# A change to a kernel

A Trainium2 kernel in raw Bass. Each change is traced through the code before it is run; then its result is given, and at the end why.

## The inputs

From the reference program:

~~~python
kernel_name = 'mk_cond_resid_d4_seqx_r2_8e56ab'
~~~

The reference program's inputs, by name, type and shape:

~~~text
x: float32 [2, 2048, 512]
cond_1024: float32 [2, 512]
L0_cond_W1: float32 [512, 512]
L0_cond_b1: float32 [512]
L0_cond_W2: float32 [512, 512]
L0_cond_b2: float32 [512]
L1_cond_Wx: float32 [512, 512]
L1_cond_Wh: float32 [512, 512]
L1_cond_b: float32 [512]
L2_cond_W_router: float32 [8, 1024]
L2_cond_router_bias: float32 [8]
L2_cond_s_w1: float32 [2, 1024, 512]
L2_cond_s_w3: float32 [2, 1024, 512]
L2_cond_s_w2: float32 [2, 512, 1024]
L2_cond_r_w1: float32 [8, 512, 512]
L2_cond_r_w2: float32 [8, 512, 512]
L3_cond_W: float32 [512, 1024]
L3_cond_b: float32 [512]
L3_cond_alpha: float32 [512]
~~~

## The kernel

This version passes the check below. Parts that the changes do not touch are left out, as marked.

~~~python
from contextlib import ExitStack
import numpy as np
import concourse.bass as bass
from concourse import mybir
ALU = mybir.AluOpType
ACT = mybir.ActivationFunctionType
AX = mybir.AxisListType
F32 = mybir.dt.float32
F32R = mybir.dt.float32r
F16 = mybir.dt.float16
I32 = mybir.dt.int32
P = 128
BATCH, TIME, D = 2, 2048, 512
KD = D // P
SEGS = 32
STEPS = TIME // SEGS
LANES = SEGS * BATCH
TOKENS = BATCH * TIME
CHUNK_STEPS = 4
CW = CHUNK_STEPS * LANES
CHUNKS = TOKENS // CW
TOL = 2.0 ** -19
ROUND_BLOCK = 4
EXPERTS = 8
SHARED_UNITS = 8
GW = 512
HALVES = 2
HTOK = TOKENS // HALVES
GROUPS = HTOK // GW
HCHUNKS = CHUNKS // HALVES
def wait_alone(eng, semaphore, value, least):
    if not isinstance(value, int):
# ... lines 33 to 131 stand in the diff
                for s in (hi_ready, lo_ready, h32_ready, hd_ready):
# ... lines 133 to 355 stand in the diff
    with ExitStack() as ctx:
        sb = lambda n, s, d=F32: ctx.enter_context(nc.sbuf_tensor(f"route_{n}", s, d))
        sem = lambda n: ctx.enter_context(nc.semaphore(f"route_{n}"))
        xb = [sb(f"x{i}", [P, KD, CW]) for i in range(NB)]
        w = sb("w", [P, KD, EXPERTS])
        bias = sb("bias", [P, EXPERTS])
        rank = sb("rank", [P, EXPERTS])
        logit = sb("logit", [EXPERTS, TOKENS])
        gt = sb("gt", [EXPERTS, TOKENS])
        T3 = [P, TILES, EXPERTS]
        s, sel, eq, key, one1, both, t1, g = (sb(n, T3) for n in ("s", "sel", "eq", "key", "one1", "both", "t1", "g"))
        top, den, ok, rec = (sb(n, [P, TILES]) for n in ("top", "den", "ok", "rec"))
        pl = [ctx.enter_context(nc.psum_tensor(f"route_pl{i}", [P, 512], F32)) for i in range(2)]
        pt = ctx.enter_context(nc.psum_tensor("route_pt", T3, F32))
        pg = ctx.enter_context(nc.psum_tensor("route_pg", [P, TOKENS // 2], F32))
        const_in, x_loaded = sem("const_in"), [sem(f"x_loaded{i}") for i in range(NB)]
        lmm, lcopy, tdone, sdone, chain, gmm, gcopy, out_done = (sem(n) for n in (
            "lmm", "lcopy", "tdone", "sdone", "chain", "gmm", "gcopy", "out_done"))
        CHAIN = 23
        block = ctx.enter_context(nc.Block())
        @block.sync
        def _(sp):
            sp.dma_start(w[:], src["router_x"]).then_inc(const_in, 16)
            sp.dma_start(bias[:], src["router_bias"].partition_broadcast(P)).then_inc(const_in, 16)
            sp.dma_start(rank[:], src["rank"]).then_inc(const_in, 16)
            for i in range(NB):
                sp.dma_start(xb[i][:], x_in[i]).then_inc(x_loaded[i], 16)
            with sp.Fori(1, CHUNKS // NB) as it:
                for i in range(NB):
                    sp.wait_ge(lmm, it * NB + i - NB + 1)
                    sp.dma_start(xb[i][:], x_in[bass.ds(it * NB + i, 1)].rearrange("o p k n -> p (o k) n")).then_inc(x_loaded[i], 16)
            sp.wait_ge(gcopy, 2)
            sp.dma_start(gates_t, gt[:]).then_inc(out_done, 16)
            sp.wait_ge(out_done, 16)
        @block.tensor
        def _(pe):
            pe.wait_ge(const_in, 48)
            with pe.Fori(0, CHUNKS // NB) as it:
                for i in range(NB):
                    pe.wait_ge(x_loaded[i], (it + 1) * 16)
                    pe.wait_ge(lcopy, it * NB + i + 1)
                    for k in range(KD):
                        mm = nc.tensor.matmul(pl[i % 2][0:EXPERTS, 0:CW], w[:, k, :], xb[i][:, k, :], start=(k == 0), stop=(k == KD - 1))
                    mm.then_inc(lmm, 1)
            pe.wait_ge(lcopy, CHUNKS + 2)
            for t in range(TILES):
                mm = nc.tensor.matmul(pt[:, t, :], logit[:, t * P:(t + 1) * P], ident[0:EXPERTS, 0:EXPERTS], start=True, stop=True)
            mm.then_inc(tdone, 1)
            pe.wait_ge(chain, CHAIN)
            for half in range(2):
                pe.wait_ge(gcopy, half)
                for t in range(TILES // 2):
                    mm = nc.tensor.matmul(pg[0:EXPERTS, t * P:(t + 1) * P], g[:, half * (TILES // 2) + t, :], ident[:], start=True, stop=True)
                mm.then_inc(gmm, 1)
        @block.scalar
        def _(act):
            act.wait_ge(tdone, 1)
            nc.scalar.activation(s[:], pt[:], ACT.Sigmoid).then_inc(sdone, 1)
        @block.vector
        def _(dve):
# ... lines 416 to 424 left out
            def link(ins):
                done[0] += 1
                ins.then_inc(chain, 1)
                dve.wait_ge(chain, done[0])
# ... lines 429 to 456 left out
def experts(nc, src, x_in, x_out, gates_t):
    with ExitStack() as ctx:
        sb = lambda n, s, d=F32: ctx.enter_context(nc.sbuf_tensor(f"moe_{n}", s, d))
        sem = lambda n: ctx.enter_context(nc.semaphore(f"moe_{n}"))
# ... lines 461 to 463 left out
        b_hi, b_lo = [sb(f"b_hi{i}", W4, F32R) for i in range(2)], [sb(f"b_lo{i}", W4, F32R) for i in range(2)]
        x_hi, x_lo = sb("x_hi", [P, HCHUNKS, KD, CW], F32R), sb("x_lo", [P, HCHUNKS, KD, CW], F32R)
        acc = sb("acc", [P, HCHUNKS, KD, CW])
        h_hi, h_lo = sb("h_hi", [P, 6, GW], F32R), sb("h_lo", [P, 6, GW], F32R)
# ... lines 468 to 470 left out
        p1 = [ctx.enter_context(nc.psum_tensor(f"moe_p1_{i}", [P, GW], F32)) for i in range(4)]
        p2 = [ctx.enter_context(nc.psum_tensor(f"moe_p2_{i}", [P, GW], F32)) for i in range(4)]
        stage_in, stage_hi, stage_free = sem("stage_in"), sem("stage_hi"), sem("stage_free")
        a_ready, b_ready, unit_done = sem("a_ready"), sem("b_ready"), sem("unit_done")
        x_loaded = [sem("x_loaded0"), sem("x_loaded1")]
        xh_ready, xl_ready, stored = sem("xh_ready"), sem("xl_ready"), sem("stored")
# ... lines 477 to 487 left out
            def _(sp):
                for s in (*emptied, *h_ready, *used, added, stage_free):
                    sp.sem_inc(s, 1)
                sp.sem_inc(unit_done, 2)
# ... lines 492 to 503 left out
        with nc.Block() as block:
            @block.sync
            def _(sp):
                with sp.Fori(0, HALVES) as hf:
                    for routed in KINDS:
                        with sp.Fori(0, 8) as u:
                            v = hf * UNITS + (8 if routed else 0) + u
                            sp.wait_ge(stage_free, v * 2 + 1)
                            sp.dma_start(stage[:], src["routed_a" if routed else "shared_a"][bass.ds(u, 1)].rearrange("o p k n -> p (o k) n")).then_inc(stage_in, 16)
                            sp.wait_ge(stage_free, v * 2 + 2)
                            sp.dma_start(stage[:, 0:tiles(routed)], src["routed_b" if routed else "shared_b"][bass.ds(u, 1)].rearrange("o p k n -> p (o k) n")).then_inc(stage_in, 16)
# ... lines 515 to 618 left out
            def _(dve):
                def item(hf, routed, it, j):
                    v, n, r, use = numbers(hf, routed, it, j)
                    nt = tiles(routed)
                    def low(m):
                        dve.wait_ge(hh_ready[m], use(m) + 1)
                        nc.vector.tensor_tensor(h_lo[:, slot(j, m), :], hb[m % 2][:], h_hi[:, slot(j, m), :].bitcast(F32), ALU.subtract).then_inc(hl_ready[m], 1)
                    for m in range(nt):
                        if not routed:
                            dve.wait_ge(curve_ready[m], hf * 32 + it * 8 + j + 1)
                            dve.wait_ge(filled[m], n + 1)
                            nc.vector.scalar_tensor_tensor(hb[m % 2][:], curve[m % 2][:], 0.125, p1[m][:], ALU.mult, ALU.mult).then_inc(emptied[m], 1)
# ... lines 631 to 633 left out
                        if routed:
                            if m == 0:
                                dve.wait_ge(gates_in[j % 2], (hf * 16 + it * 4 + j // 2 + 1) * 16)
                            nc.vector.tensor_tensor(hb[m % 2][:], curve[m % 2][:], gb[j % 2][:], ALU.mult).then_inc(h_ready[m], 1)
                        else:
                            dve.wait_ge(filled[m + 2], n + 1)
                            nc.vector.tensor_tensor(hb[m % 2][:], hb[m % 2][:], p1[m + 2][:], ALU.mult).then_inc(emptied[m + 2], 1)
                    low(nt - 1)
                def add(hf, routed, it, j):
                    v, n, r, use = numbers(hf, routed, it, j)
                    g = j % GROUPS
                    dve.wait_ge(used[1], n + 2)
                    for m in range(4):
                        a = acc[:, 2 * g:2 * g + 2, m, :]
                        ins = nc.vector.tensor_tensor(a, a, p2[m][:].rearrange("p (c n) -> p c n", c=2), ALU.add)
                        if m == 0 and g == GROUPS - 1:
                            ins.then_inc(unit_done, 1)
                    ins.then_inc(added, 1)
                with dve.Fori(0, HALVES) as hf:
                    for c in range(HCHUNKS):
                        dve.wait_ge(xh_ready, hf * HCHUNKS + c + 1)
                        nc.vector.tensor_tensor(x_lo[:, c], acc[:, c], x_hi[:, c].bitcast(F32), ALU.subtract).then_inc(xl_ready, 1)
                    for routed in KINDS:
                        with dve.Fori(0, ITER) as it:
                            for j in range(8):
                                item(hf, routed, it, j)
                                if j:
                                    add(hf, routed, it, j - 1)
                            add(hf, routed, it, 7)
def build(nc, src, out, x2, x3, gates_t):
# ... lines 664 to 686 stand in the diff
        return np.ascontiguousarray(w.reshape(-1, P, w.shape[-1]).transpose(1, 0, 2))
    def column(v):
        return np.ascontiguousarray(v.reshape(KD, P).T)
    x = a["x"].reshape(BATCH, SEGS, CHUNKS, CHUNK_STEPS, KD, P).transpose(2, 5, 4, 3, 1, 0).reshape(CHUNKS, P, KD, CW)
    w3 = a["L3_cond_W"]
    wr = a["L2_cond_W_router"]
    q = D // 2
    s1, s3 = (a[f"L2_cond_s_{n}"].reshape(SHARED_UNITS, q, D).transpose(0, 2, 1) for n in ("w1", "w3"))
    sa = np.concatenate([s1, s3], axis=2)
    s2 = a["L2_cond_s_w2"].transpose(0, 2, 1).reshape(SHARED_UNITS, q, D)
    cut = lambda w: np.ascontiguousarray(w.reshape(w.shape[0], -1, P, w.shape[-1]).transpose(0, 2, 1, 3))
    return {
        "x": np.ascontiguousarray(x),
        "cond": np.ascontiguousarray(a["cond_1024"].T.reshape(KD, P, BATCH).transpose(1, 0, 2)),
        "w1": rows(a["L0_cond_W1"].T), "b1": column(a["L0_cond_b1"]),
        "w2": rows(a["L0_cond_W2"].T), "b2": column(a["L0_cond_b2"]),
# ... lines 703 to 714 left out
def declare(nc, arrays):
    from concourse import mybir as _mybir
    src = {n: nc.dram_tensor(f"in_{n}", a.shape, _mybir.dt.from_np(a.dtype), kind="ExternalInput").ap() for n, a in arrays.items()}
    shape = (CHUNKS, P, KD, CW)
    out = nc.dram_tensor("out_0", shape, F32, kind="ExternalOutput").ap()
    x2 = nc.dram_tensor("x2", shape, F32, kind="Internal").ap()
    x3 = nc.dram_tensor("x3", shape, F32, kind="Internal").ap()
# ... lines 722 to 731 left out
~~~

## The check

Each version is built for the chip and then run in the instruction-level simulator with its race detector on. The run must end, and the outputs must be finite and agree with the reference within bounds. A version can fail by a data race, a semaphore race, a deadlock, NaN or inf, wrong values, a read of memory that it has not written, or a refusal by the build. The simulator fills memory that was never written with NaN and refuses most reads of bytes that still belong to an earlier tile.

## Change 1, to the kernel above

~~~diff
--- before.py
+++ after.py
@@ -33,99 +33,88 @@
         eng.compute_val(value)
     eng.wait_ge(semaphore, least)
     eng.wait_ge(semaphore, value)
-def load_x(sp, xs, x_in, x_loaded):
-    with sp.Fori(0, CHUNKS) as c:
-        sp.dma_start(xs[:, bass.ds(c, 1)], x_in[bass.ds(c, 1)].rearrange("o p k n -> p o k n")).then_inc(x_loaded, 16)
-def setup_gate(nc, src, gate2, cond, lt, early):
-    with ExitStack() as ctx:
-        sb = lambda n, s, d=F32: ctx.enter_context(nc.sbuf_tensor(n, s, d))
-        sem = lambda n: ctx.enter_context(nc.semaphore(n))
-        w1 = sb("gate_w1", [P, KD, D])
-        w2 = sb("gate_w2", [P, KD, D])
-        wrt = sb("gate_wrt", [P, KD, EXPERTS])
-        b12 = sb("gate_b", [P, 2, KD])
-        pre = sb("gate_pre", [P, KD, BATCH])
-        sig = sb("gate_sig", [P, KD, BATCH])
-        hid = sb("gate_hid", [P, KD, BATCH])
-        ps = [ctx.enter_context(nc.psum_tensor(f"gate_ps{i}", [P, 512], F32)) for i in range(3)]
-        loaded, mm_done, pre_done = sem("gate_loaded"), sem("gate_mm_done"), sem("gate_pre_done")
-        sig_done, hid_done, g_done = sem("gate_sig_done"), sem("gate_hid_done"), sem("gate_g_done")
-        block = ctx.enter_context(nc.Block())
-        @block.sync
-        def _(sp):
-            sp.dma_start(cond[:], src["cond"]).then_inc(loaded, 16)
-            sp.dma_start(b12[:, 0, :], src["b1"]).then_inc(loaded, 16)
-            sp.dma_start(b12[:, 1, :], src["b2"]).then_inc(loaded, 16)
-            sp.dma_start(wrt[:], src["router_t"]).then_inc(loaded, 16)
-            sp.dma_start(w1[:], src["w1"]).then_inc(loaded, 16)
-            sp.dma_start(w2[:], src["w2"]).then_inc(loaded, 16)
-            load_x(sp, early[0], src["x"], early[1])
-        @block.tensor
-        def _(pe):
-            pe.wait_ge(loaded, 96)
-            for k in range(KD):
-                mm = nc.tensor.matmul(ps[2][0:EXPERTS, 0:BATCH], wrt[:, k, :], cond[:, k, :], start=(k == 0), stop=(k == KD - 1))
-            for layer, (w, x) in enumerate(((w1, cond), (w2, hid))):
-                if layer == 1:
-                    pe.wait_ge(hid_done, 1)
-                for m in range(KD):
-                    for k in range(KD):
-                        mm = nc.tensor.matmul(ps[layer][:, BATCH * m:BATCH * m + BATCH], w[:, k, m * P:(m + 1) * P], x[:, k, :],
-                                              start=(k == 0), stop=(k == KD - 1))
-                mm.then_inc(mm_done, 1)
-        @block.vector
-        def _(dve):
-            def add_bias(layer):
-                dve.wait_ge(mm_done, layer + 1)
-                nc.vector.tensor_tensor(pre[:], ps[layer][:, 0:KD * BATCH].rearrange("p (m b) -> p m b", b=BATCH),
-                                        b12[:, layer, :].unsqueeze(2).broadcast_to([P, KD, BATCH]), ALU.add).then_inc(pre_done, 1)
-            add_bias(0)
-            nc.vector.tensor_copy(lt[:], ps[2][0:EXPERTS, 0:BATCH]).then_inc(g_done, 1)
-            dve.wait_ge(sig_done, 1)
-            nc.vector.tensor_tensor(hid[:], pre[:], sig[:], ALU.mult).then_inc(hid_done, 1)
-            dve.wait_ge(hid_done, 1)
-            add_bias(1)
-            dve.wait_ge(sig_done, 2)
-            nc.vector.tensor_scalar(gate2[:], sig[:], 2.0, None, ALU.add).then_inc(g_done, 1)
-        @block.scalar
-        def _(act):
-            for layer in range(2):
-                act.wait_ge(pre_done, layer + 1)
-                if layer == 1:
-                    act.wait_ge(hid_done, 1)
-                nc.scalar.activation(sig[:], pre[:], ACT.Sigmoid).then_inc(sig_done, 1)
-def scan_layer(nc, name, src, x_in, x_out, cond, ident, ones, gate2, leaky, early=None):
+def scan_layer(nc, name, src, x_in, x_out, cond, ident, ones, warm, leaky, gate=None):
+    WARM = warm // CHUNK_STEPS
+    SKIP = CHUNKS - WARM
+    assert WARM % 2 == 0 and WARM >= 4
+    CHECK_LINKS = 6
     with ExitStack() as ctx:
         sb = lambda n, s, d=F32: ctx.enter_context(nc.sbuf_tensor(f"{name}_{n}", s, d))
         sem = lambda n: ctx.enter_context(nc.semaphore(f"{name}_{n}"))
-        xs, x_loaded = early if early else (sb("xs", [P, CHUNKS, KD, CW]), sem("x_loaded"))
+        psum = lambda n, s: ctx.enter_context(nc.psum_tensor(f"{name}_{n}", s, F32))
+        xs = sb("xs", [P, CHUNKS, KD, CW])
         wraw = sb("wraw", [P, 2, KD, D])
-        wscaled = sb("wscaled", [P, KD, D])
         wr_hi, wr_lo = sb("wr_hi", [P, KD, D], F16), sb("wr_lo", [P, KD, D], F16)
         wx_hi, wx_lo = sb("wx_hi", [P, KD, D], F32R), sb("wx_lo", [P, KD, D], F32R)
         brow, bs = sb("brow", [1, D]), sb("bs", [1, D])
-        b_hi, b_lo = sb("b_hi", [1, D], F32R), sb("b_lo", [1, D], F32R)
-        one_f, one_r = sb("one_f", [1, CW]), sb("one_r", [1, CW], F32R)
+        b_lo, b2 = sb("b_lo", [1, D], F32R), sb("b2", [2, D], F32R)
+        one_f, one_r = sb("one_f", [2, CW]), sb("one_r", [2, CW], F32R)
         mx = sb("mx", [P, 4])
         scale, inv_scale = sb("scale", [P, 1]), sb("inv_scale", [P, 1])
-        decay = sb("decay", [P, KD])
         x_hi = [sb(f"x_hi{i}", [P, KD, CW], F32R) for i in range(2)]
         x_lo = [sb(f"x_lo{i}", [P, KD, CW], F32R) for i in range(2)]
         hist = [sb(f"hist{i}", [P, KD, CW]) for i in range(2)]
         xo = [sb(f"xo{i}", [P, KD, CW]) for i in range(2)]
         h_hi, h_lo = sb("h_hi", [P, KD, LANES + BATCH], F16), sb("h_lo", [P, KD, LANES + BATCH], F16)
-        hd = sb("hd", [P, KD, LANES + BATCH])
-        gt, gz, arg = sb("gt", [P, KD, LANES]), sb("gz", [P, KD, LANES]), sb("arg", [P, KD, LANES])
         e_prev, e_diff = sb("e_prev", [P, KD, LANES - BATCH]), sb("e_diff", [P, KD, LANES - BATCH])
         running = sb("running", [1, 1], I32)
-        acc = [ctx.enter_context(nc.psum_tensor(f"{name}_acc{i}", [P, KD, CW], F32)) for i in range(2)]
-        pm = ctx.enter_context(nc.psum_tensor(f"{name}_pm", [P, 512], F32))
-        w_in, w_mm, w_chain = sem("w_in"), sem("w_mm"), sem("w_chain")
-        bulk_done = sem("bulk_done")
+        acc = [psum(f"acc{i}", [P, KD, CW]) for i in range(2)]
+        pm = psum("pm", [P, 512])
+        if leaky:
+            decay = sb("decay", [P, KD])
+            hd = sb("hd", [P, KD, LANES + BATCH])
+            gt, gz, arg = sb("gt", [P, KD, LANES]), sb("gz", [P, KD, LANES]), sb("arg", [P, KD, LANES])
+        if gate:
+            w1, w2 = sb("w1", [P, KD, D]), sb("w2", [P, KD, D])
+            wrt, b12 = sb("wrt", [P, KD, EXPERTS]), sb("b12", [P, 2, KD])
+            pre, sig, hid = (sb(n, [P, KD, BATCH]) for n in ("pre", "sig", "hid"))
+            gate2 = sb("gate2", [P, KD, BATCH])
+            pg = [psum(f"pg{i}", [P, 512]) for i in range(3)]
+            cond_in, w1_in, w2_in = sem("cond_in"), sem("w1_in"), sem("w2_in")
+            g_mm, pre_done, sig_done, hid_done, gate_done = (sem(n) for n in ("g_mm", "pre_done", "sig_done", "hid_done", "gate_done"))
+            x_scaled = sem("x_scaled")
+        wr_in, wx_in, b_in = sem("wr_in"), sem("wx_in"), sem("b_in")
+        x_loaded = [sem(f"x_loaded{i}") for i in range(CHUNKS // 2)]
+        zeroed, w_chain, w_mm = sem("zeroed"), sem("w_chain"), sem("w_mm")
+        wr_hi_ready, wx_hi_ready, wr_ready, wx_ready = sem("wr_hi_ready"), sem("wx_hi_ready"), sem("wr_ready"), sem("wx_ready")
+        b_lo_ready, b_ready, h0_ready = sem("b_lo_ready"), sem("b_ready"), sem("h0_ready")
+        x_hi_ready, x_ready, bulk_done = sem("x_hi_ready"), sem("x_ready"), sem("bulk_done")
+        pre_ready, g_ready, gz_ready, arg_ready = sem("pre_ready"), sem("g_ready"), sem("gz_ready"), sem("arg_ready")
+        hi_ready, lo_ready, h32_ready, hd_ready = sem("hi_ready"), sem("lo_ready"), sem("h32_ready"), sem("hd_ready")
         summed = sem("summed")
-        hi_ready, lo_ready = sem("hi_ready"), sem("lo_ready")
-        h32_ready, hd_ready = sem("h32_ready"), sem("hd_ready")
         stored = [sem("stored0"), sem("stored1")]
+        check, check_row = sem("check"), sem("check_row")
+        def over_rounds(eng, warm_round, full_round):
+            with eng.register(f"{name}_{eng.engine.name}_running") as go:
+                warm_round()
+                full_round(1)
+                eng.wait_ge(check, CHECK_LINKS)
+                eng.reg_load(go, running[0:1, 0:1])
+                with eng.Fori(0, SEGS // ROUND_BLOCK) as rb:
+                    with eng.If_ne(go, 0):
+                        with eng.Fori(0, ROUND_BLOCK) as ri:
+                            with eng.If_ne(go, 0):
+                                r = rb * ROUND_BLOCK + ri + 2
+                                full_round(r)
+                                wait_alone(eng, check, r * CHECK_LINKS, CHECK_LINKS)
+                                eng.reg_load(go, running[0:1, 0:1])
+        def warm_chunks(chunk):
+            for i in range(WARM):
+                chunk(i, i % 2, SKIP + i, None, None, (SKIP + i + 2) % CHUNKS)
+        def full_chunks(eng, r, chunk):
+            o0, u0 = (r - 1) * CHUNKS, (r - 1) * (CHUNKS // 2)
+            q0 = o0 + WARM
+            chunk(q0, 0, 0, o0, u0, 2)
+            with eng.Fori(0, 6) as i:
+                chunk(q0 + i * 2 + 1, 1, i * 2 + 1, o0 + i * 2 + 1, u0 + i, i * 2 + 3)
+                chunk(q0 + i * 2 + 2, 0, i * 2 + 2, o0 + i * 2 + 2, u0 + i + 1, i * 2 + 4)
+            chunk(q0 + 13, 1, 13, o0 + 13, u0 + 6, 15)
+            chunk(q0 + 14, 0, 14, o0 + 14, u0 + 7, None)
+            chunk(q0 + 15, 1, 15, o0 + 15, u0 + 7, None)
+        is_first = lambda c, j: isinstance(c, int) and c == 0 and j == 0
+        is_end = lambda c, o: o is not None and isinstance(c, int) and c == CHUNKS - 1
+        xs_chunk = lambda c: xs[:, bass.ds(c, 1)].rearrange("p o k n -> p (o k) n")
+        quarter = lambda c, j: xs[:, bass.ds(c, 1), j, :].rearrange("p o n -> p (o n)")
         with nc.Block() as block:
             @block.sync
             def _(sp):
@@ -133,223 +122,288 @@
                     sp.sem_inc(s, 1)
                 for s in stored:
                     sp.sem_inc(s, 16)
-                sp.dma_start(wraw[:, 0], src["wr"]).then_inc(w_in, 16)
-                sp.dma_start(wraw[:, 1], src["wx"]).then_inc(w_in, 16)
-                sp.dma_start(brow[:], src["b"]).then_inc(w_in, 16)
+                sp.sem_inc(summed, 2)
+                if gate:
+                    sp.dma_start(ident[:], gate["ident"]).then_inc(cond_in, 16)
+                    sp.dma_start(ones[:], gate["ones"]).then_inc(cond_in, 16)
+                    sp.dma_start(cond[:], gate["cond"]).then_inc(cond_in, 16)
+                sp.dma_start(wraw[:, 0], src["wr"]).then_inc(wr_in, 16)
+                if gate:
+                    sp.dma_start(b12[:, 0, :], gate["b1"]).then_inc(cond_in, 16)
+                    sp.dma_start(b12[:, 1, :], gate["b2"]).then_inc(cond_in, 16)
+                    sp.dma_start(wrt[:], gate["router_t"]).then_inc(cond_in, 16)
+                    sp.dma_start(w1[:], gate["w1"]).then_inc(w1_in, 16)
+                    sp.dma_start(w2[:], gate["w2"]).then_inc(w2_in, 16)
+                sp.dma_start(brow[:], src["b"]).then_inc(b_in, 16)
                 if leaky:
-                    sp.dma_start(decay[:], src["alpha"]).then_inc(w_in, 16)
-                if not early:
-                    load_x(sp, xs, x_in, x_loaded)
+                    sp.dma_start(decay[:], src["alpha"]).then_inc(b_in, 16)
+                sp.dma_start(wraw[:, 1], src["wx"]).then_inc(wx_in, 16)
+                for i in range(CHUNKS // 2):
+                    c = (SKIP + 2 * i) % CHUNKS
+                    sp.dma_start(xs[:, c:c + 2], x_in[c:c + 2].rearrange("c p k n -> p c k n")).then_inc(x_loaded[c // 2], 16)
+                sp.wait_ge(b_lo_ready, 1)
+                sp.dma_start(b2[1:2, :].bitcast(F32), b_lo[:].bitcast(F32)).then_inc(b_ready, 16)
+                def store(q, p, c, o, u, ahead):
+                    sp.wait_ge(summed, o + 3)
+                    sp.dma_start(x_out[bass.ds(c, 1)].rearrange("o p k n -> p (o k) n"), xo[p][:]).then_inc(stored[p], 16)
+                def full_round(r):
+                    full_chunks(sp, r, store)
+                    for p in range(2):
+                        wait_alone(sp, stored[p], r * (CHUNKS // 2) * 16 + 16, 16)
+                over_rounds(sp, lambda: None, full_round)
             @block.gpsimd
             def _(pool):
-                nc.gpsimd.memset(xo[0][:], 0.0).then_inc(summed, 2)
-                nc.gpsimd.memset(xo[1][:], 0.0).then_inc(bulk_done, 2)
-            @block.scalar
-            def _(act):
-                act.wait_ge(x_loaded, 16 * CHUNKS)
-                if gate2 is not None:
-                    for k in range(KD):
-                        for b in range(BATCH):
-                            xkb = xs[:, :, k, :].rearrange("p c (n b) -> p c n b", b=BATCH)[:, :, :, b]
-                            nc.scalar.activation(xkb, xkb, ACT.Copy, scale=gate2[:, k, b:b + 1])
+                nc.gpsimd.memset(one_f[:], 1.0).then_inc(zeroed, 1)
+                nc.gpsimd.memset(h_hi[:], 0.0).then_inc(zeroed, 1)
+                nc.gpsimd.memset(h_lo[:], 0.0).then_inc(zeroed, 1)
+                if leaky:
+                    nc.gpsimd.memset(hd[:], 0.0).then_inc(zeroed, 1)
             @block.tensor
             def _(pe):
-                pe.wait_ge(w_chain, 3)
+                if gate:
+                    pe.wait_ge(cond_in, 96)
+                    for k in range(KD):
+                        mm = nc.tensor.matmul(pg[2][0:EXPERTS, 0:BATCH], wrt[:, k, :], cond[:, k, :], start=(k == 0), stop=(k == KD - 1))
+                pe.wait_ge(w_chain, 1)
                 nc.tensor.matmul(pm[0:1, 0:P], mx[:, 2:3], ident[:], start=True, stop=True).then_inc(w_mm, 1)
-                pe.wait_ge(w_chain, 4)
+                pe.wait_ge(w_chain, 2)
                 nc.tensor.matmul(pm[:, P:P + 1], ones[:], mx[0:1, 3:4], start=True, stop=True).then_inc(w_mm, 1)
-            @block.vector
-            def _(dve):
-                done = [0]
-                def step(ins):
-                    done[0] += 1
-                    ins.then_inc(w_chain, 1)
-                    dve.wait_ge(w_chain, done[0])
-                dve.wait_ge(w_in, 64 if leaky else 48)
-                step(nc.vector.tensor_reduce(mx[:, 0:1], wraw[:, 0], AX.XY, ALU.max))
-                step(nc.vector.tensor_reduce(mx[:, 1:2], wraw[:, 0], AX.XY, ALU.min))
-                step(nc.vector.scalar_tensor_tensor(mx[:, 2:3], mx[:, 1:2], -1.0, mx[:, 0:1], ALU.mult, ALU.max))
-                dve.wait_ge(w_mm, 1)
-                step(nc.vector.tensor_reduce(mx[0:1, 3:4], pm[0:1, 0:P], AX.X, ALU.max))
-                dve.wait_ge(w_mm, 2)
-                step(nc.vector.tensor_scalar(mx[:, 0:1], pm[:, P:P + 1], 2.0 ** -80, 2.0 ** 100, ALU.max, ALU.min))
-                step(nc.vector.tensor_single_scalar(mx[:, 1:2].bitcast(I32), mx[:, 0:1].bitcast(I32), 0x7F800000, ALU.bitwise_and))
-                step(nc.vector.tensor_scalar(inv_scale[:], mx[:, 1:2], 2.0 ** -13, None, ALU.mult))
-                step(nc.vector.tensor_scalar(scale[:].bitcast(I32), mx[:, 1:2].bitcast(I32), -1.0, float((254 + 13) << 23), ALU.mult, ALU.add))
-                step(nc.vector.tensor_scalar(wscaled[:], wraw[:, 0], scale[:, 0:1], None, ALU.mult))
-                step(nc.vector.tensor_copy(wr_hi[:], wscaled[:]))
-                step(nc.vector.tensor_tensor(wr_lo[:], wscaled[:], wr_hi[:], ALU.subtract))
-                step(nc.vector.tensor_scalar(wscaled[:], wraw[:, 1], scale[:, 0:1], None, ALU.mult))
-                step(nc.vector.tensor_copy(wx_hi[:], wscaled[:]))
-                step(nc.vector.tensor_tensor(wx_lo[:], wscaled[:], wx_hi[:].bitcast(F32), ALU.subtract))
-                step(nc.vector.tensor_scalar(bs[:], brow[:], scale[0:1, 0:1], None, ALU.mult))
-                step(nc.vector.tensor_copy(b_hi[:], bs[:]))
-                step(nc.vector.tensor_tensor(b_lo[:], bs[:], b_hi[:].bitcast(F32), ALU.subtract))
-                step(nc.vector.memset(one_f[:], 1.0))
-                step(nc.vector.tensor_copy(one_r[:], one_f[:]))
-                step(nc.vector.memset(h_hi[:], 0.0))
-                step(nc.vector.memset(h_lo[:], 0.0))
-                step(nc.vector.memset(hd[:], 0.0))
-                step(nc.vector.memset(e_prev[:], 0.0))
-                step(nc.vector.tensor_copy(h_hi[:, :, 0:BATCH], cond[:]))
-                step(nc.vector.tensor_tensor(h_lo[:, :, 0:BATCH], cond[:], h_hi[:, :, 0:BATCH], ALU.subtract))
-                if leaky:
-                    step(nc.vector.tensor_scalar(decay[:], decay[:], -1.0, 1.0, ALU.mult, ALU.add))
-                    step(nc.vector.tensor_tensor(hd[:, :, 0:BATCH], cond[:], decay[:].unsqueeze(2).broadcast_to([P, KD, BATCH]), ALU.mult))
-        x_ready = sem("x_ready")
-        x_hi_ready = sem("x_hi_ready")
-        pre_ready = sem("pre_ready")
-        g_ready, gz_ready, arg_ready = sem("g_ready"), sem("gz_ready"), sem("arg_ready")
-        check = sem("check")
-        check_row = sem("check_row")
-        CHECK_LINKS = 6
-        def over_rounds(eng, round_program):
-            with eng.register(f"{name}_{eng.engine.name}_running") as go:
-                eng.reg_mov(go, 1)
-                with eng.Fori(0, SEGS // ROUND_BLOCK) as rb:
-                    with eng.If_ne(go, 0):
-                        with eng.Fori(0, ROUND_BLOCK) as ri:
-                            with eng.If_ne(go, 0):
-                                r = rb * ROUND_BLOCK + ri
-                                round_program(r)
-                                wait_alone(eng, check, (r + 1) * CHECK_LINKS, CHECK_LINKS)
-                                eng.reg_load(go, running[0:1, 0:1])
-        def over_chunks(eng, r, chunk_program):
-            q0, u0 = r * CHUNKS, r * (CHUNKS // 2)
-            chunk_program(q0, 0, 0, u0)
-            with eng.Fori(0, CHUNKS // 2 - 1) as i:
-                chunk_program(q0 + i * 2 + 1, 1, i * 2 + 1, u0 + i)
-                chunk_program(q0 + i * 2 + 2, 0, i * 2 + 2, u0 + i + 1)
-            chunk_program(q0 + CHUNKS - 1, 1, CHUNKS - 1, u0 + CHUNKS // 2 - 1)
-        with nc.Block() as block:
-            @block.sync
-            def _(sp):
-                def store(q, p, c, use):
-                    sp.wait_ge(summed, q + 3)
-                    sp.dma_start(x_out[bass.ds(c, 1)].rearrange("o p k n -> p (o k) n"), xo[p][:]).then_inc(stored[p], 16)
-                def one_round(r):
-                    over_chunks(sp, r, store)
-                    for p in range(2):
-                        wait_alone(sp, stored[p], (r + 1) * (CHUNKS // 2) * 16 + 16, 16)
-                over_rounds(sp, one_round)
-            @block.gpsimd
-            def _(pool):
-                def split(q, p, c):
-                    xc = xs[:, bass.ds(c, 1)].rearrange("p o k n -> p (o k) n")
-                    wait_alone(pool, bulk_done, q + 1, 1)
-                    nc.gpsimd.tensor_copy(x_hi[p][:], xc).then_inc(x_hi_ready, 1)
-                    wait_alone(pool, x_hi_ready, q + 1, 1)
-                    nc.gpsimd.tensor_tensor(x_lo[p][:], xc, x_hi[p][:].bitcast(F32), ALU.subtract).then_inc(x_ready, 1)
-                def add_states(q, p, c, use):
-                    xc = xs[:, bass.ds(c, 1)].rearrange("p o k n -> p (o k) n")
-                    pool.wait_ge(h32_ready, (q + 1) * CHUNK_STEPS + 1)
-                    wait_alone(pool, stored[p], (use + 1) * 16, 16)
-                    nc.gpsimd.tensor_tensor(xo[p][:], xc, hist[p][:], ALU.add).then_inc(summed, 1)
-                def chunk(q, p, c, use):
-                    if not (isinstance(c, int) and c == CHUNKS - 1):
-                        split(q + 1, 1 - p, c + 1)
-                    if not (isinstance(c, int) and c == 0):
-                        add_states(q - 1, 1 - p, c - 1, use if p else use - 1)
-                def one_round(r):
-                    split(r * CHUNKS, 0, 0)
-                    over_chunks(pool, r, chunk)
-                    add_states(r * CHUNKS + CHUNKS - 1, 1, CHUNKS - 1, (r + 1) * (CHUNKS // 2) - 1)
-                over_rounds(pool, one_round)
-            @block.tensor
-            def _(pe):
-                def bulk(q_next, p, m):
+                if gate:
+                    for layer, (w, x, w_in) in enumerate(((w1, cond, w1_in), (w2, hid, w2_in))):
+                        pe.wait_ge(w_in, 16)
+                        if layer == 1:
+                            pe.wait_ge(hid_done, 1)
+                        for m in range(KD):
+                            for k in range(KD):
+                                mm = nc.tensor.matmul(pg[layer][:, BATCH * m:BATCH * m + BATCH], w[:, k, m * P:(m + 1) * P], x[:, k, :],
+                                                      start=(k == 0), stop=(k == KD - 1))
+                        mm.then_inc(g_mm, 1)
+                def bulk(q, p, m):
                     if m == 0:
-                        pe.wait_ge(x_ready, q_next + 1)
+                        pe.wait_ge(x_ready, q * KD + KD)
                     cols = slice(m * P, (m + 1) * P)
-                    nc.tensor.matmul(acc[p][:, m, :], b_hi[:, cols], one_r[:], start=(m % 2 == 0), stop=False, skip_group_check=True)
-                    nc.tensor.matmul(acc[p][:, m, :], b_lo[:, cols], one_r[:], start=False, stop=False, skip_group_check=True)
                     for k in range(KD):
                         for w, x in ((wx_hi, x_hi), (wx_lo, x_hi), (wx_hi, x_lo)):
-                            mm = nc.tensor.matmul(acc[p][:, m, :], w[:, k, cols], x[p][:, k, :], start=False, stop=False, skip_group_check=True)
+                            nc.tensor.matmul(acc[p][:, m, :], w[:, k, cols], x[p][:, k, :], start=(m % 2 == 0 and k == 0 and x is x_hi and w is wx_hi),
+                                             stop=False, skip_group_check=True)
+                    mm = nc.tensor.matmul(acc[p][:, m, :], b2[:, cols], one_r[:], start=False, stop=False, skip_group_check=True)
                     if m == KD - 1:
                         mm.then_inc(bulk_done, 1)
-                def chunk(q, p, c, use):
+                def chunk(q, p, c, o, u, ahead):
                     for j in range(CHUNK_STEPS):
                         s = q * CHUNK_STEPS + j
-                        o = 0 if isinstance(c, int) and c == 0 and j == 0 else BATCH
+                        at = 0 if is_first(c, j) else BATCH
                         out = [acc[p][:, m, j * LANES:(j + 1) * LANES] for m in range(KD)]
                         pe.wait_ge(hi_ready, s + 1)
-                        if not leaky:
-                            pe.wait_ge(h32_ready, s + 1)
                         for m in range(KD):
                             for k in range(KD):
                                 for w in (wr_hi, wr_lo):
-                                    nc.tensor.matmul(out[m], w[:, k, m * P:(m + 1) * P], h_hi[:, k, o:o + LANES], start=False, stop=False,
+                                    nc.tensor.matmul(out[m], w[:, k, m * P:(m + 1) * P], h_hi[:, k, at:at + LANES], start=False, stop=False,
                                                      skip_group_check=True)
                         pe.wait_ge(lo_ready, s + 1)
                         for m in range(KD):
                             for k in range(KD):
-                                mm = nc.tensor.matmul(out[m], wr_hi[:, k, m * P:(m + 1) * P], h_lo[:, k, o:o + LANES], start=False,
+                                mm = nc.tensor.matmul(out[m], wr_hi[:, k, m * P:(m + 1) * P], h_lo[:, k, at:at + LANES], start=False,
                                                       stop=(k == KD - 1), skip_group_check=True)
                         mm.then_inc(pre_ready, 1)
-                        if not (isinstance(c, int) and c == CHUNKS - 1):
+                        if not is_end(c, o):
                             bulk(q + 1, 1 - p, j)
-                def one_round(r):
+                def warm_round():
+                    pe.wait_ge(wx_ready, 1)
+                    pe.wait_ge(b_ready, 16)
                     for m in range(KD):
-                        bulk(r * CHUNKS, 0, m)
-                    over_chunks(pe, r, chunk)
-                    pe.wait_ge(check, r * CHECK_LINKS + 4)
+                        bulk(0, 0, m)
+                    pe.wait_ge(wr_ready, 1)
+                    pe.wait_ge(h0_ready, 1)
+                    warm_chunks(chunk)
+                def full_round(r):
+                    if not isinstance(r, int):
+                        for m in range(KD):
+                            bulk((r - 1) * CHUNKS + WARM, 0, m)
+                    full_chunks(pe, r, chunk)
+                    pe.wait_ge(check, (r - 1) * CHECK_LINKS + 4)
                     nc.tensor.matmul(pm[0:1, 0:P], mx[:, 2:3], ident[:], start=True, stop=True).then_inc(check_row, 1)
-                over_rounds(pe, one_round)
+                over_rounds(pe, warm_round, full_round)
             @block.scalar
             def _(act):
-                def chunk(q, p, c, use):
+                if gate:
+                    act.wait_ge(pre_done, 1)
+                    nc.scalar.activation(sig[:], pre[:], ACT.Sigmoid).then_inc(sig_done, 1)
+                act.wait_ge(wr_in, 16)
+                act.wait_ge(w_chain, 6)
+                nc.scalar.activation(wr_hi[:], wraw[:, 0], ACT.Copy, scale=scale[:, 0:1]).then_inc(wr_hi_ready, 1)
+                act.wait_ge(wx_in, 16)
+                nc.scalar.activation(wx_hi[:], wraw[:, 1], ACT.Copy, scale=scale[:, 0:1]).then_inc(wx_hi_ready, 1)
+                if gate:
+                    act.wait_ge(pre_done, 2)
+                    act.wait_ge(hid_done, 1)
+                    nc.scalar.activation(sig[:], pre[:], ACT.Sigmoid).then_inc(sig_done, 1)
+                def split(q, p, c, j):
+                    if j == 0 and isinstance(c, int) and (gate or c % 2 == 0) and isinstance(q, int):
+                        if gate:
+                            act.wait_ge(x_scaled, ((c - SKIP) % CHUNKS + 1) * KD)
+                        else:
+                            act.wait_ge(x_loaded[c // 2], 16)
+                    nc.scalar.copy(x_hi[p][:, j, :], quarter(c, j)).then_inc(x_hi_ready, 1)
+                def chunk(q, p, c, o, u, ahead):
                     for j in range(CHUNK_STEPS):
                         s = q * CHUNK_STEPS + j
                         cols = slice(j * LANES, (j + 1) * LANES)
-                        pre, in_scale = acc[p][:, :, cols], inv_scale[:, 0:1]
+                        pre_act, in_scale = acc[p][:, :, cols], inv_scale[:, 0:1]
                         act.wait_ge(pre_ready, s + 1)
                         if leaky:
-                            nc.scalar.activation(gt[:], pre, ACT.Sigmoid, scale=in_scale).then_inc(g_ready, 1)
+                            nc.scalar.activation(gt[:], pre_act, ACT.Sigmoid, scale=in_scale).then_inc(g_ready, 1)
+                            pre_act, in_scale = arg[:], 1.0
+                            if ahead is not None:
+                                if j == 0:
+                                    act.wait_ge(bulk_done, q + 1)
+                                split(q + 2, p, ahead, j)
                             act.wait_ge(arg_ready, s + 1)
-                            pre, in_scale = arg[:], 1.0
-                        if j == 0:
-                            act.wait_ge(summed, q + 1)
-                        nc.scalar.activation(h_hi[:, :, BATCH:], pre, ACT.Tanh, scale=in_scale).then_inc(hi_ready, 1)
-                        nc.scalar.activation(hist[p][:, :, cols], pre, ACT.Tanh, scale=in_scale).then_inc(h32_ready, 1)
-                over_rounds(act, lambda r: over_chunks(act, r, chunk))
+                        if j == 0 and o is not None:
+                            act.wait_ge(summed, o + 1)
+                        nc.scalar.activation(h_hi[:, :, BATCH:], pre_act, ACT.Tanh, scale=in_scale).then_inc(hi_ready, 1)
+                        nc.scalar.activation(hist[p][:, :, cols], pre_act, ACT.Tanh, scale=in_scale).then_inc(h32_ready, 1)
+                        if not leaky and ahead is not None:
+                            if j == 0:
+                                act.wait_ge(bulk_done, q + 1)
+                            split(q + 2, p, ahead, j)
+                def warm_round():
+                    for i in range(2):
+                        for k in range(KD):
+                            split(i, i, SKIP + i, k)
+                    warm_chunks(chunk)
+                def full_round(r):
+                    if not isinstance(r, int):
+                        q0 = (r - 1) * CHUNKS + WARM
+                        wait_alone(act, bulk_done, q0, WARM)
+                        for i in range(2):
+                            for k in range(KD):
+                                split(q0 + i, i, i, k)
+                    full_chunks(act, r, chunk)
+                over_rounds(act, warm_round, full_round)
             @block.vector
             def _(dve):
-                def chunk(q, p, c, use):
+                done = [0]
+                def link(ins):
+                    done[0] += 1
+                    ins.then_inc(w_chain, 1)
+                    dve.wait_ge(w_chain, done[0])
+                dve.wait_ge(wr_in, 16)
+                link(nc.vector.tensor_reduce(mx[:, 2:3], wraw[:, 0], AX.XY, ALU.max, apply_absolute_value=True))
+                dve.wait_ge(w_mm, 1)
+                link(nc.vector.tensor_reduce(mx[0:1, 3:4], pm[0:1, 0:P], AX.X, ALU.max))
+                dve.wait_ge(w_mm, 2)
+                link(nc.vector.tensor_scalar(mx[:, 0:1], pm[:, P:P + 1], 2.0 ** -80, 2.0 ** 100, ALU.max, ALU.min))
+                link(nc.vector.tensor_single_scalar(mx[:, 1:2].bitcast(I32), mx[:, 0:1].bitcast(I32), 0x7F800000, ALU.bitwise_and))
+                link(nc.vector.tensor_scalar(inv_scale[:], mx[:, 1:2], 2.0 ** -13, None, ALU.mult))
+                link(nc.vector.tensor_scalar(scale[:].bitcast(I32), mx[:, 1:2].bitcast(I32), -1.0, float((254 + 13) << 23), ALU.mult, ALU.add))
+                def gate_bias(layer):
+                    dve.wait_ge(g_mm, layer + 1)
+                    nc.vector.tensor_tensor(pre[:], pg[layer][:, 0:KD * BATCH].rearrange("p (m b) -> p m b", b=BATCH),
+                                            b12[:, layer, :].unsqueeze(2).broadcast_to([P, KD, BATCH]), ALU.add).then_inc(pre_done, 1)
+                def scale_x(c, k):
+                    if c % 2 == 0 and k == 0:
+                        dve.wait_ge(x_loaded[c // 2], 16)
+                    part = xs[:, c, k, :].rearrange("p (n b) -> p n b", b=BATCH)
+                    nc.vector.tensor_tensor(part, part, gate2[:, k, :].unsqueeze(1).broadcast_to([P, CW // BATCH, BATCH]), ALU.mult).then_inc(x_scaled, 1)
+                def low(q, p, c, j):
+                    dve.wait_ge(x_hi_ready, q * KD + j + 1)
+                    nc.vector.tensor_tensor(x_lo[p][:, j, :], quarter(c, j), x_hi[p][:, j, :].bitcast(F32), ALU.subtract).then_inc(x_ready, 1)
+                if gate:
+                    dve.wait_ge(cond_in, 96)
+                    gate_bias(0)
+                    nc.vector.tensor_copy(gate["lt"][:], pg[2][0:EXPERTS, 0:BATCH])
+                    dve.wait_ge(sig_done, 1)
+                    nc.vector.tensor_tensor(hid[:], pre[:], sig[:], ALU.mult).then_inc(hid_done, 1)
+                dve.wait_ge(wr_hi_ready, 1)
+                nc.vector.scalar_tensor_tensor(wr_lo[:], wraw[:, 0], scale[:, 0:1], wr_hi[:], ALU.mult, ALU.subtract).then_inc(wr_ready, 1)
+                dve.wait_ge(b_in, 32 if leaky else 16)
+                link(nc.vector.tensor_scalar(bs[:], brow[:], scale[0:1, 0:1], None, ALU.mult))
+                link(nc.vector.tensor_copy(b2[0:1, :], bs[:]))
+                nc.vector.tensor_tensor(b_lo[:], bs[:], b2[0:1, :].bitcast(F32), ALU.subtract).then_inc(b_lo_ready, 1)
+                dve.wait_ge(zeroed, 4 if leaky else 3)
+                nc.vector.tensor_copy(one_r[:], one_f[:])
+                link(nc.vector.tensor_copy(h_hi[:, :, 0:BATCH], cond[:]))
+                last = nc.vector.tensor_tensor(h_lo[:, :, 0:BATCH], cond[:], h_hi[:, :, 0:BATCH], ALU.subtract)
+                if leaky:
+                    link(nc.vector.tensor_scalar(decay[:], decay[:], -1.0, 1.0, ALU.mult, ALU.add))
+                    last = nc.vector.tensor_tensor(hd[:, :, 0:BATCH], cond[:], decay[:].unsqueeze(2).broadcast_to([P, KD, BATCH]), ALU.mult)
+                last.then_inc(h0_ready, 1)
+                if gate:
+                    dve.wait_ge(hid_done, 1)
+                    gate_bias(1)
+                    dve.wait_ge(sig_done, 2)
+                    nc.vector.tensor_scalar(gate2[:], sig[:], 2.0, None, ALU.add).then_inc(gate_done, 1)
+                    dve.wait_ge(gate_done, 1)
+                    for k in range(KD):
+                        scale_x(SKIP, k)
+                dve.wait_ge(wx_hi_ready, 1)
+                nc.vector.scalar_tensor_tensor(wx_lo[:], wraw[:, 1], scale[:, 0:1], wx_hi[:], ALU.mult, ALU.subtract).then_inc(wx_ready, 1)
+                def chunk(q, p, c, o, u, ahead):
                     for j in range(CHUNK_STEPS):
                         s = q * CHUNK_STEPS + j
-                        o = 0 if isinstance(c, int) and c == 0 and j == 0 else BATCH
+                        at = 0 if is_first(c, j) else BATCH
                         cols = slice(j * LANES, (j + 1) * LANES)
                         if leaky:
-                            z = xs[:, bass.ds(c, 1), :, cols].rearrange("p o k n -> p (o k) n")
+                            z = xs_chunk(c)[:, :, cols]
                             dve.wait_ge(g_ready, s + 1)
                             nc.vector.tensor_tensor(gz[:], gt[:], z, ALU.mult).then_inc(gz_ready, 1)
                             dve.wait_ge(gz_ready, s + 1)
                             dve.wait_ge(hd_ready, s + 1)
-                            nc.vector.tensor_tensor(arg[:], gz[:], hd[:, :, o:o + LANES], ALU.add).then_inc(arg_ready, 1)
+                            nc.vector.tensor_tensor(arg[:], gz[:], hd[:, :, at:at + LANES], ALU.add).then_inc(arg_ready, 1)
+                            if ahead is not None:
+                                low(q + 2, p, ahead, j)
                         dve.wait_ge(h32_ready, s + 2)
                         dve.wait_ge(hi_ready, s + 2)
                         nc.vector.tensor_tensor(h_lo[:, :, BATCH:], hist[p][:, :, cols], h_hi[:, :, BATCH:], ALU.subtract).then_inc(lo_ready, 1)
                         if leaky:
                             nc.vector.tensor_tensor(hd[:, :, BATCH:], hist[p][:, :, cols], decay[:].unsqueeze(2).broadcast_to([P, KD, LANES]),
                                                     ALU.mult).then_inc(hd_ready, 1)
-                def one_round(r):
-                    over_chunks(dve, r, chunk)
-                    done = [0]
-                    def link(ins):
-                        done[0] += 1
+                        if o is not None:
+                            if j == 0:
+                                wait_alone(dve, stored[p], (u + 1) * 16, 16)
+                            add = nc.vector.tensor_tensor(xo[p][:, :, cols], xs_chunk(c)[:, :, cols], hist[p][:, :, cols], ALU.add)
+                            if j == CHUNK_STEPS - 1:
+                                add.then_inc(summed, 1)
+                        if not leaky and ahead is not None:
+                            low(q + 2, p, ahead, j)
+                        if gate and o is None:
+                            for n in range(2):
+                                i = (q * CHUNK_STEPS + j) * 2 + n
+                                if i < (CHUNKS - 4) * KD:
+                                    scale_x((SKIP + 4 + i // KD) % CHUNKS, i % KD)
+                def warm_round():
+                    for k in range(KD):
+                        low(0, 0, SKIP, k)
+                    if gate:
+                        for i in range(1, 4):
+                            for k in range(KD):
+                                scale_x((SKIP + i) % CHUNKS, k)
+                    for k in range(KD):
+                        low(1, 1, SKIP + 1, k)
+                    warm_chunks(chunk)
+                    nc.vector.tensor_copy(e_prev[:], hist[1][:, :, CW - LANES:CW - BATCH])
+                def full_round(r):
+                    if not isinstance(r, int):
+                        for i in range(2):
+                            for k in range(KD):
+                                low((r - 1) * CHUNKS + WARM + i, i, i, k)
+                    full_chunks(dve, r, chunk)
+                    seen = [0]
+                    def tied(ins):
+                        seen[0] += 1
                         ins.then_inc(check, 1)
-                        dve.wait_ge(check, r * CHECK_LINKS + done[0])
+                        dve.wait_ge(check, (r - 1) * CHECK_LINKS + seen[0])
                     end = hist[1][:, :, CW - LANES:CW - BATCH]
-                    link(nc.vector.tensor_tensor(e_diff[:], end, e_prev[:], ALU.subtract))
+                    tied(nc.vector.tensor_tensor(e_diff[:], end, e_prev[:], ALU.subtract))
                     nc.vector.tensor_copy(e_prev[:], end)
-                    link(nc.vector.tensor_reduce(mx[:, 0:1], e_diff[:], AX.XY, ALU.max))
-                    link(nc.vector.tensor_reduce(mx[:, 1:2], e_diff[:], AX.XY, ALU.min))
-                    link(nc.vector.scalar_tensor_tensor(mx[:, 2:3], mx[:, 1:2], -1.0, mx[:, 0:1], ALU.mult, ALU.max))
-                    dve.wait_ge(check_row, r + 1)
-                    link(nc.vector.tensor_reduce(mx[0:1, 3:4], pm[0:1, 0:P], AX.X, ALU.max))
-                    link(nc.vector.tensor_scalar(running[:], mx[0:1, 3:4], TOL, None, ALU.is_gt))
-                over_rounds(dve, one_round)
+                    tied(nc.vector.tensor_reduce(mx[:, 0:1], e_diff[:], AX.XY, ALU.max))
+                    tied(nc.vector.tensor_reduce(mx[:, 1:2], e_diff[:], AX.XY, ALU.min))
+                    tied(nc.vector.scalar_tensor_tensor(mx[:, 2:3], mx[:, 1:2], -1.0, mx[:, 0:1], ALU.mult, ALU.max))
+                    dve.wait_ge(check_row, r)
+                    tied(nc.vector.tensor_reduce(mx[0:1, 3:4], pm[0:1, 0:P], AX.X, ALU.max))
+                    tied(nc.vector.tensor_scalar(running[:], mx[0:1, 3:4], TOL, None, ALU.is_gt))
+                over_rounds(dve, warm_round, full_round)
 def route(nc, src, x_in, gates_t, lt, ident):
     TILES = TOKENS // P
     NB = 4
@@ -664,23 +718,14 @@
     with ExitStack() as ctx:
         sb = lambda n, s, d=F32: ctx.enter_context(nc.sbuf_tensor(n, s, d))
         ident, ones = sb("ident", [P, P]), sb("ones", [1, P])
-        cond, gate2, lt = sb("cond", [P, KD, BATCH]), sb("gate2", [P, KD, BATCH]), sb("lt", [EXPERTS, BATCH])
-        const_in = ctx.enter_context(nc.semaphore("const_in"))
-        with nc.Block() as block:
-            @block.sync
-            def _(sp):
-                sp.dma_start(ident[:], src["ident"]).then_inc(const_in, 16)
-                sp.dma_start(ones[:], src["ones"]).then_inc(const_in, 16)
-                sp.wait_ge(const_in, 32)
+        cond, lt = sb("cond", [P, KD, BATCH]), sb("lt", [EXPERTS, BATCH])
         l1 = {"wx": src["l1_wx"], "wr": src["l1_wr"], "b": src["l1_b"]}
         l3 = {"wx": src["l3_wx"], "wr": src["l3_wr"], "b": src["l3_b"], "alpha": src["l3_alpha"]}
-        with ExitStack() as first:
-            early = (first.enter_context(nc.sbuf_tensor("rnn_xs", [P, CHUNKS, KD, CW], F32)), first.enter_context(nc.semaphore("rnn_x_loaded")))
-            setup_gate(nc, src, gate2, cond, lt, early)
-            scan_layer(nc, "rnn", l1, src["x"], x2, cond, ident, ones, gate2, False, early)
+        gate = {n: src[n] for n in ("ident", "ones", "cond", "w1", "w2", "b1", "b2", "router_t")}
+        scan_layer(nc, "rnn", l1, src["x"], x2, cond, ident, ones, 24, False, {**gate, "lt": lt})
         route(nc, src, x2, gates_t, lt, ident)
         experts(nc, src, x2, x3, gates_t)
-        scan_layer(nc, "leaky", l3, x3, out, cond, ident, ones, None, True)
+        scan_layer(nc, "leaky", l3, x3, out, cond, ident, ones, 56, True)
 def layout(inputs):
     a = {k: np.asarray(v) for k, v in inputs.items()}
     def rows(w):
~~~

### Trace

1. Hunks in order.
- Hunk 1 removes `load_x` and `setup_gate`. `scan_layer` takes `warm` and `gate`; it gains gate buffers, PSUM `pg`, per-pair `x_loaded`, a warm round, and `full_chunks`, which replaces `over_chunks`.
- Hunk 2, sync: all input DMAs move into the same block as the compute, and `sp.sem_inc(summed, 2)` replaces the increment of `summed` made by a gpsimd memset.
- Hunk 2, gpsimd: only memsets remain. The splits go to ScalarE (high) and VectorE (low), and the residual add goes to VectorE.
- Hunk 2, tensor: gate matmuls are added, the bias becomes a two-row matmul through `b2`, and in `chunk` the lines `if not leaky: pe.wait_ge(h32_ready, s + 1)` disappear.
- Hunk 2, scalar and vector: weight splits, `x_scaled`, `low`, and the stopping check with `r - 1`.
- Hunk 3, `build`: the setup block goes, and the layers are called with warm 24 and 56.

2. Space. For rnn, per partition: xs 64 KiB, wraw 16, wr 8, wx 16, the bias rows 8, one_f and one_r 2, x_hi/x_lo/hist/xo 32, w1 and w2 16, small ones about 5. That is near 167 KiB, far below 208. PSUM: acc is [P, 4, 256] fp32 = 4 KiB = 2 banks, twice, so 4; pm 1; pg 3; total 8 of 8. It fits.

3. Start-up cycle? The DVE chain needs `wr_in`, then PE's `w_mm`. PE first waits `cond_in >= 96`, and there are six DMAs: ident, ones, cond, b1, b2, router_t, so 96. ACT waits `pre_done >= 1`, which DVE gives after its six links and `g_mm` 1. PE's layer 0 needs only `w1_in`. DVE's `hid` needs `sig_done` 1. ACT then makes wr_hi after `w_chain >= 6`, and wx_hi. Layer 1 needs `hid_done`, already given. No cycle.

4. Are bias and ones ready at the first bulk? `b2[0:1]` is linked before `b_lo`, and row 1 arrives by DMA after `b_lo_ready`; PE waits `b_ready` 16. `one_r` covers both partitions, filled after `zeroed` 3 or 4, ahead of the instruction that raises `wx_ready` on the FIFO DVE queue with waited links between. The initial state is covered by `h0_ready`. Closed by those waits.

5. Accumulation flags. `start` is true only at m even, k = 0, wx_hi with x_hi. Bank 0 holds m = 0, 1 and bank 1 holds m = 2, 3. For m = 1 the bits are clear, so its first matmul overwrites and the later ones add. The recurrent matmuls then add. Correct.

6. x counts for rnn: WARM 6, SKIP 10. Warm chunk 0 looks ahead to c = 12, needing `x_scaled` (2+1)*4 = 12. DVE pre-scales chunks 10 to 13, which is 16. The warm steps scale two quarters each: 6*4*2 = 48, so 64 in all. Warm chunk 5 looks ahead to c = 1, needing 28; DVE has 16 plus 8 per finished warm chunk. Full chunk 0 looks ahead to c = 2, needing 36. Quarter waits hold. In leaky, SKIP 2, `x_loaded` is waited at each even c, and the last pair, 0 and 1, is waited at ahead = 0.

7. Chunk and store counters. `summed` starts at 2. ACT at chunk o waits o+1, so the add for o-2 is done. SP waits o+3, so add o is done. `stored[p]` starts at 16; DVE at use u waits (u+1)*16, correct for u = 0 and for u = 7 (128 = 16 + 7*16). At r = 2, q0 = 16+WARM, matching total bulks: 6 + 16. `check_row` waits r and the tied waits use (r-1)*6. Consistent.

8. Initial increments by SP in the same block. `hi_ready` 1 is needed by PE before any pre_ready, hence before ACT's first increment. The DVE waits at s+2 need SP's one and ACT's. `lo_ready` and `hd_ready` behave the same. No foreign increment satisfies them early.

9. What did the removed `h32_ready` wait protect? In rnn, `pre_act` is `acc[p][:, :, cols]` for both tanh activations. ACT does `h_hi` with `hi_ready`, then `hist` with `h32_ready`, and the second also reads acc[p], across both banks. PE at the next step runs `pe.wait_ge(hi_ready, s + 1)` and immediately issues matmuls into `acc[p][:, m, j*64:(j+1)*64]` for m = 0..3.

Take warm chunk q = 0, p = 0, step j = 0 (s = 0). PE raises pre_ready to 1, runs `bulk(1, 1, 0)` on acc[1], then enters j = 1, s = 1, waiting `hi_ready >= 2`. ACT's first tanh gives that. ACT's second tanh reads acc[0] columns 0:64 of every m, banks 0 and 1, all partitions. PE writes columns 64:128 of the same banks. Columns are disjoint, banks and quadrants identical.

10. Is there another order between them? PE's `lo_ready` wait does follow `h32_ready` through DVE's subtract, but it stands after the 32 hi matmuls. `bulk(q+1)` waits only `x_ready` at m = 0, and that x was split earlier. ACT's `split` comes after the hist tanh, but nothing PE waits for in that step carries it. So nothing orders the hist read of step s-1 before the hi matmuls of step s when j is 1, 2 or 3.

11. Could timing hide it? In the middle chunks 13 bulk matmuls stand between pre_ready and the next step, and likely outlast two short tanhs. In the last chunk, c = 15, `is_end` is true and no bulk runs: PE waits for hi_ready and starts at once, just as the hist tanh starts on the same bank. That is a real overlap in every full round. The Trainium skill's PSUM page says a TensorE write and a ScalarE read in one bank and quadrant collide even at disjoint columns, with an error and wrong read data.

12. Same place elsewhere. At a chunk border, j = 0 writes the other acc, and the next bulk into this acc comes after `lo_ready`, so the last hist read is done. In leaky, the tanhs read `arg` in SBUF; the Sigmoid reads acc before arg_ready, hence before hi_ready. Only rnn is exposed.

13. h_hi reuse: ACT overwrites it after pre_ready, which follows PE's lo matmuls and, through lo_ready, DVE's read. x_hi[p] reuse: `bulk_done >= q + 1` precedes split. Both close.

14. Weighing: counts, space and start-up hold. The fault is the unordered ScalarE read of acc for `hist` against TensorE's writes in the same two banks. It is met first in the rnn layer's warm round as an ordering fault, and as true overlap at c = 15. The forecast is a data race of the PSUM bank kind, with wrong values only behind it.

Verdict before the run: it fails with a data race (chance of passing: 7 in 100).

### Result

The version failed with a data race.

~~~text
PsumBankConflict: PSUM bank conflict (core 0): PE WRITE(rnn_acc0) and the earlier Activation READ(rnn_acc0) both use PSUM bank 0, partitions 0-31, and nothing orders them: the earlier instruction is Activation instruction #14 and engine PE is only synchronized with Activation instructions through #13.
Prior Instruction I-5031 : ACT Activation out=[dt.float32@rnn_hist0_set:[[1024, 128], [256, 4], [1, 64]]] in=[dt.float32@rnn_acc0_set:[[1024, 128], [256, 4], [1, 64]], 0, dt.float32@rnn_inv_scale_set:[[1, 128], [1, 1]], 0] func=ActivationFunctionType.Tanh  update:S[rnn_h32_ready]++1
Current Instruction I-390 :  PE Matmult wait:S[rnn_hi_ready]>=2 out=[dt.float32@rnn_acc0_set+64:[[1024, 128], [1, 64]]] in=[dt.float16@rnn_h_hi_set+2:[[264, 128], [1, 64]], dt.float16@rnn_wr_hi_set:[[2048, 128], [1, 128]]] start_tensor_calc=False stop_tensor_calc=False tile_size=(128, 128) tile_position=(0, 0) 
~~~

## Trying a fix

Step 9 found it: PE matmul I-390, released by `rnn_hi_ready>=2`, writes `rnn_acc0` while Activation instruction #14 (I-5031, the Tanh into `rnn_hist0` that raises `rnn_h32_ready`) reads bank 0. PE is ordered only through #13. The repair returns the deleted non-leaky `h32_ready` wait.

~~~diff
--- before.py
+++ after.py
@@ -196,4 +196,6 @@
                         out = [acc[p][:, m, j * LANES:(j + 1) * LANES] for m in range(KD)]
                         pe.wait_ge(hi_ready, s + 1)
+                        if not leaky:
+                            pe.wait_ge(h32_ready, s + 1)
                         for m in range(KD):
                             for k in range(KD):
~~~

With SP's initial 1, `h32_ready >= s + 1` counts the `hist` Tanh of step s - 1, so its PSUM read ends before the next step's first matmul, including c = 15. ACT issues that Tanh without waiting on the blocked PE step, so no cycle appears. Buffers and counts stay as they are. The remaining risk is a second fault in the rewritten start-up or round changes; the rnn and leaky counts traced by hand hold. Chance of passing: 84 in 100.

The patched version passed the check.

The run confirms that the restored wait cures the reported fault; the patched version was not run on a chip. The wait gives up the overlap of the non-leaky `hist` tanh with the next step's high matmuls. At j = 0 it orders more than needed, since those matmuls write the other `acc`. "the rnn and leaky counts traced by hand hold" is not quite true: step 6's 28 is 32. The leaky layer needs no such wait.

## Why change 1 failed

The deciding rule, in the message and in the Trainium skill's PSUM page, is that two engines may not use one bank and quadrant at once, even at disjoint columns. Before the change, the non-leaky `h32_ready` wait ordered the `hist` tanh's read of `acc` before the next step's matmuls. The page reports a collision error and wrong read data on trn2, so on a chip the run would be harmed whenever the two accesses overlap. That overlap is not run here.

The trace in hindsight. Steps 9 and 10 decided it.

Step 6 is false in "Warm chunk 5 looks ahead to c = 1, needing 28": ((1 - 10) mod 16 + 1) * 4 is 32. Its closing still holds: by the step's own rate the vector engine has raised `x_scaled` to 16 + 5*8 = 56 before warm chunk 5, which is above 32.

Step 11's "likely outlast two short tanhs" is a guess about timing that no run shows; so is the real overlap at c = 15. The patched version, which adds only the wait, supports the closings on start-up, space and counters as far as the build and the simulator check them.

To carry over. When a change drops a semaphore wait in front of matmuls, list every ScalarE or VectorE read or write of the same PSUM bank and quadrant, including a second read by a later activation, and find the remaining wait that covers each of them. Disjoint columns do not separate engines within one bank and quadrant.
